# A change to a kernel

A Trainium2 kernel in raw Bass. Each change is traced through the code before it is run; then its result is given, and at the end why.

## The inputs

The reference program's inputs, by name, type and shape:

~~~text
x: float32 [4, 512, 128]
ctx_1024: float32 [4, 154, 128]
mask_Bx1xSxS2_ik1: int32 [4, 1, 512, 154]
L0_attn_Wk: float32 [128, 128]
L0_attn_Wq: float32 [128, 128]
L0_attn_Wv: float32 [128, 128]
L0_xattn_wq: float32 [128, 128]
L0_xattn_bq: float32 [128]
L0_xattn_wk: float32 [128, 128]
L0_xattn_bk: float32 [128]
L0_xattn_wv: float32 [128, 128]
L0_xattn_bv: float32 [128]
L0_xattn_wo: float32 [128, 128]
L0_xattn_bo: float32 [128]
L0_ffn_Wq: float32 [128, 128]
L0_ffn_bq: float32 [128]
L0_ffn_Wk: float32 [128, 128]
L0_ffn_bk: float32 [128]
L0_ffn_Wv: float32 [128, 128]
L0_ffn_bv: float32 [128]
L0_ffn_Wo: float32 [128, 128]
L0_ffn_bo: float32 [128]
L0_ffn_Wg: float32 [128, 8]
L0_ffn_bg: float32 [8]
L0_ffn_W1: float32 [8, 128, 512]
L0_ffn_b1: float32 [8, 512]
L0_ffn_W2: float32 [8, 512, 128]
L0_ffn_b2: float32 [8, 128]
L0_ffn_g1: float32 [128]
L0_ffn_be1: float32 [128]
L0_ffn_g2: float32 [128]
L0_ffn_be2: float32 [128]
~~~

## The kernel

This version passes the check below. Parts that the changes do not touch are left out, as marked.

~~~python
from contextlib import ExitStack
import numpy as np
import concourse.bass as bass
from concourse import mybir
F32 = mybir.dt.float32
F32R = mybir.dt.float32r
BF16 = mybir.dt.bfloat16
I32 = mybir.dt.int32
ALU = mybir.AluOpType
ACT = mybir.ActivationFunctionType
AX = mybir.AxisListType
P = 128
B = 4
S = 512
T = S // P
D = 128
H = 16
DH = D // H
HG = 4
G = H // HG
BLK = P // HG
KC = 154
# ... lines 23 to 29 left out
SCALE_A = float(1.0 / np.sqrt(np.float32(D)))
SCALE_H = float(1.0 / np.sqrt(np.float32(DH)))
ROW_XBQ, ROW_XBK, ROW_FBQ, ROW_FBK, ROW_G1, ROW_BE1 = range(6)
NROWS = 6
COL_FBQR, COL_FBKR = NROWS, NROWS + 1
VEC_XBV, VEC_XBO, VEC_FBV, VEC_FBO, VEC_G2, VEC_BE2, VEC_G1, VEC_BE1 = range(8)
def shape_constants():
# ... lines 37 to 39 left out
    for which, slots in enumerate(((1, 2), (3,), (1, 3), (2,))):
        for g in range(G):
            for hh in range(HG):
                for j in slots:
                    for d in range(DH):
                        sel[which, (HG * g + hh) * DH + d, g, BLK * hh + DH * j + d] = 1
    rep = np.zeros((P, P), np.float32)
    for hh in range(HG):
        for k in range(KT0):
            rep[k, BLK * hh + k] = 1
    rot = np.zeros((P, P), np.float32)
    half = DH // 2
    for h in range(H):
# ... lines 53 to 58 left out
    cos = np.tile(np.cos(emb).T, (H, 1)).astype(np.float32)
    sin = np.tile(np.sin(emb).T, (H, 1)).astype(np.float32)
    misc = np.zeros((P, MISC), np.float32)
    misc[:, 0:T] = -0.5
    misc[::BLK, 4] = 1.0
    misc[:, 8:8 + T * NE] = np.tile(NE - np.arange(NE), T)[None, :]
    misc[:, 40:40 + NE * T] = np.tile(P * np.arange(T), NE)[None, :]
    misc[:, 72:72 + NE * NE] = np.tril(np.ones((NE, NE)), -1).reshape(1, -1)
    misc[:, 136:136 + NT * (NE - 1)] = np.repeat(np.arange(NT), NE - 1)[None, :]
    lt = np.triu(np.ones((P, P), np.float32), 1)
    return dict(eye=eye, tri=tri, lt=lt, sel=sel, rep=rep, rot=rot, cos=cos, sin=sin, misc=misc)
class Own:
    def __init__(self, eng, sem):
        self.eng, self.sem, self.n = eng, sem, 0
    def inc(self, ins):
        self.n += 1
        return ins.then_inc(self.sem, 1)
    def wait(self):
        if self.n:
            self.eng.wait_ge(self.sem, self.n)
H_BANKS, Y_BANK = (6, 5), 7
NEXP = 2 * G * T
# ... lines 81 to 90 stand in the diff
NT = (2 * S + NE * (P - 1)) // P
YG = 4
NG = -(-NT // YG)
WP = 2 * FF + FC
WSLOTS = 5
MISC = 256
TURN_BANKS = (6, 5, 7, 6)
RANK_BANK = 6
OUT_AFTER = 12
W_AHEAD = 2
RANKS_AT = 9
GATE_AT = ((1, 2), (3, 4), (5, 6), (7, 8), (9, 10), (11, 12), (13,), (14,), (15,), (), (16, 17), (18, 19), (20, 21),
           (22, 23), (24,), ())
MOE_GAPS = (("w0", 0), ("w1", 0), ("w2", 0), ("w3", 1), ("w4", 1), ("w5a", 1), ("w5b", 1), ("w6", 0),
            ("o0", 1), ("o1", 1), ("o2", 1), ("o3", 1),
            ("ta", 0), ("tb", 1), ("tc", 1), ("td", 1), ("te", 1), ("tf", 0),
            ("x0", 1), ("x1", 1), ("x2", 1), ("xq", 0))
MOE_FLUSH = ("w6", "o3", "xq")
X_GAP_AT = {1: "x0", 3: "x1", 5: "x2", 7: "xq"}
X_GAPS = tuple(X_GAP_AT.values())
LAST_GAPS = ("ta", "tb", "tc", "td", "te", "tf") + X_GAPS
# ... lines 112 to 122 left out
        return range(NT)
    done = 0
    for name, count in MOE_GAPS:
        n = gap_tiles(name).stop
        upto = n if name in MOE_FLUSH else max(n - 1, done)
        if name == label:
            return range(done, upto)
        done = upto
def gap_groups(label):
    return [i // YG for i in gap_downs(label) if i % YG == YG - 1 or i == NT - 1]
def h_bank(p, i):
    for label in ONE_H_BANK:
        if p < B - 1 and i in gap_tiles(label):
            return H_BANKS[0]
    return H_BANKS[i % 2]
def h_free(p, i):
    return max([j + 1 for j in range(i) if h_bank(p, j) == h_bank(p, i)], default=0)
def rank_bank(p):
    return RANK_BANK if p < B - 1 else 0
def b2_loads(n):
    return sum(min(YG, NT - YG * (m % NG)) for m in range(n % 2, n + 1, 2))
# ... lines 144 to 153 stand in the diff
        def sb(name, shape, dt=F32):
            return stack.enter_context(nc.sbuf_tensor(name, shape, dt))
        def sem(name):
            return stack.enter_context(nc.semaphore(name))
        eye = sb("eye", [P, P])
        eye_r = sb("eye_r", [P, P], F32R)
        eye_b = sb("eye_b", [P, P], BF16)
        tri_b = sb("tri_b", [P, P], BF16)
        sel_r = sb("sel_r", [P, 4, G, P], F32R)
        rep_b = sb("rep_b", [P, P], BF16)
        cos = sb("cos", [P, S])
        sin = sb("sin", [P, S])
        misc = sb("misc", [P, MISC])
        exponent = misc[:, 0:T]
        ones_row = misc[:, 4:5]
        rank = misc[:, 8:8 + T * NE].rearrange("p (t e) -> p t e", t=T)
        full_tiles = misc[:, 40:40 + NE * T].rearrange("p (e j) -> p e j", e=NE)
        lower = misc[:, 72:72 + NE * NE].rearrange("p (e f) -> p e f", e=NE)
        tile_no = misc[:, 136:136 + NT * (NE - 1)].rearrange("p (i e) -> p i e", i=NT)
        lt_b = sb("lt_b", [P, P], BF16)
        ones_b = sb("ones_b", [P, P], BF16)
        euler = sb("euler", [P, T])
        wa = sb("wa", [P, 3, D])
        wx = sb("wx", [P, 4, D])
        wf = sb("wf", [P, 4, D])
        wfr = sb("wfr", [P, 2, D])
        wg = sb("wg", [P, NE])
        wp = sb("wp", [P, WSLOTS, WP])
        b2r = sb("b2r", [P, 2 * YG, D])
        cols = sb("cols", [P, NROWS + 2])
        vecs = sb("vecs", [P, 8, D])
        bg = sb("bg", [P, NE])
        xin = sb("xin", [P, T, D])
        ctx = sb("ctx", [P, 2, D])
# ... lines 188 to 193 left out
        hat1 = sb("hat1", [P, T, D])
        hat3 = sb("hat3", [P, T, D])
        hatT = sb("hatT", [P, S])
        hatT0 = hatT
        va = sb("va", [P, T, D])
# ... lines 199 to 202 left out
        xa = sb("xa", [P, T, D])
        xab = sb("xab", [P, T, D])
# ... lines 205 to 207 left out
        mTt = sb("mTt", [BLK, S], BF16)
        kbd = sb("kbd", [P, G, HG, KC], F32R)
        ktail = sb("ktail", [P, G, P], F32R)
        vx = sb("vx", [P, H, BLK])
        vxt = sb("vxt", [P, G, P])
        pxt = sb("pxt", [P, 2, S])
        kTa, qTa = pxt[:, 0], pxt[:, 1]
# ... lines 215 to 218 left out
        kst = sb("kst", [P, G, S], F32R)
        qst = sb("qst", [P, G, S], F32R)
        q2st = sb("q2st", [P, G, S], F32R)
        nm = sb("nm", [P, T, G, P], F32R)
        px = sb("px", [P, 2, HG, S])
# ... lines 224 to 226 left out
        tri, rows = px[:, 1, 1, 0:P], px[0:NROWS, 1, 1, P:2 * P]
# ... lines 228 to 230 left out
        rs = sb("rs", [P, T, H])
        on = sb("on", [P, T, D])
        onT = sb("onT", [P, S])
        x2 = sb("x2", [P, T, D])
        x2b = sb("x2b", [P, 2, T, D])
        vf = sb("vf", [P, T, H, BLK])
        xn = sb("xn", [P, 2, T, D])
# ... lines 238 to 254 left out
        xs = sb("xs", [P, NT, D])
# ... lines 256 to 258 left out
        yg = sb("yg", [P, 2, T, D])
        outb = yg[:, 1]
        banks = stack.enter_context(nc.psum_tensor("banks", [P, 8, 512], F32))
        bank = [banks[:, i, :] for i in range(8)]
        k = {name: sem(name) for name in (
# ... lines 264 to 268 left out
            "ln_turned0", "ln_turned1", "ln_turned2", "ln_turned3", "ln_T0", "ln_T1", "ln_T2", "ln_T3",
            "a_kq", "a_vp", "a_k", "a_q", "a_v", "a_scores", "a_max", "a_probs", "a_turned", "a_probsT", "a_out",
# ... lines 271 to 275 left out
            "f_proj", "f_vp", "f_rope", "f_full", "f_hi", "f_lo", "f_v", "f_st_mm", "f_qst0", "f_st", "f_s1", "f_max",
            "f_q2_mm", "f_q2", "f_s2", "f_exp", "f_av", "f_ot", "f_ot3",
# ... lines 278 to 288 left out
        def bc(v):
            return vecs[:, v, :].unsqueeze(1).to_broadcast([P, T, D])
        def blk(hh):
            return slice(BLK * hh, BLK * (hh + 1))
        A_BANKS = (1, 1, 2, 0)
        XQ_BANKS = (1, 2, 4, 5)
# ... lines 295 to 300 left out
        def diagonal(hh):
            return kbd[blk(hh), :, hh, :].rearrange("p (b g) k -> p b g k", b=2)
        def key_stacks(hh):
            return banks[blk(hh), 1:3, 0:2 * KC].rearrange("p b (g k) -> p b g k", g=2)
        @block.sync
        def _(sp):
            front_loads = [
                (eye[:], consts["eye"]), (tri, consts["tri"]), (misc[:], consts["misc"]),
                (wa[:, 0, :], w["L0_attn_Wk"]), (wa[:, 1, :], w["L0_attn_Wq"]), (wa[:, 2, :], w["L0_attn_Wv"]),
# ... lines 310 to 320 left out
            for r, n in ((ROW_XBQ, "L0_xattn_bq"), (ROW_XBK, "L0_xattn_bk"), (ROW_FBQ, "L0_ffn_bq"),
                         (ROW_FBK, "L0_ffn_bk"), (ROW_G1, "L0_ffn_g1"), (ROW_BE1, "L0_ffn_be1")):
                loads.append((rows[r:r + 1, :], w[n].rearrange("(a d) -> a d", a=1)))
            for v, n in ((VEC_XBV, "L0_xattn_bv"), (VEC_XBO, "L0_xattn_bo"), (VEC_FBV, "L0_ffn_bv"),
                         (VEC_FBO, "L0_ffn_bo"), (VEC_G2, "L0_ffn_g2"), (VEC_BE2, "L0_ffn_be2"),
                         (VEC_G1, "L0_ffn_g1"), (VEC_BE1, "L0_ffn_be1")):
                loads.append((vecs[:, v, :], w[n].partition_broadcast(P)))
            loads.append((bg[:], w["L0_ffn_bg"].partition_broadcast(P)))
# ... lines 329 to 378 left out
            for dst, src in front_loads:
                sp.dma_start(dst, src).then_inc(k["front_loaded"], 16)
            for dst, src in loads:
                sp.dma_start(dst, src).then_inc(k["loaded"], 16)
# ... lines 383 to 385 left out
            sp.dma_start(xs_dram.rearrange("(p a) d -> p (a d)", p=P),
                         nm[:].bitcast(F32).rearrange("p t g q -> p (t g q)")[:, 0:NT * P]).then_inc(k["xs_zeroed"], 16)
# ... lines 388 to 413 left out
        def _(pool):
            for tile in (kbd, ktail, nm):
# ... lines 416 to 504 left out
        def _(act):
# ... lines 506 to 531 left out
            def a_probs_turned(n):
                if n:
                    act.wait_ge(k["f_av"], T * G * n)
                for t in range(T):
                    act.wait_ge(k["a_turned"], T * n + max(t, 1) + 1)
                    act.activation(pTa[:, t, 0:(t + 1) * P], a_scores(t), ACT.Copy).then_inc(k["a_probsT"], 1)
            def tail(p):
# ... lines 539 to 543 left out
                if ahead:
                    gelus(p - 1, "ta")
                if ahead:
                    gelus(p - 1, "tb")
                if after:
                    act.wait_ge(k["on_turned"], 2 * p + 2)
                    act.activation(onT[:], bank[4], ACT.Copy).then_inc(k["onT_ready"], 1)
                if ahead:
                    act.wait_ge(k["c_turned"], n + 1)
                    act.activation(ctxT[:], bank[0][:, 0:KC], ACT.Copy).then_inc(k["ctxT_ready"], 1)
                    act.wait_ge(k["m_turned"], n + 1)
                    act.activation(mT[:], bank[2].bitcast(BF16)[:, 0:S], ACT.Copy).then_inc(k["mT_ready"], 1)
                    act.activation(mTt[0:KT0, :], bank[2].bitcast(BF16)[0:KT0, S:2 * S], ACT.Copy).then_inc(k["mT_ready"], 1)
# ... lines 557 to 564 left out
                if ahead:
                    act.wait_ge(k["x_kst_mm"], n + 1)
                    for hh in (0, 2):
                        act.activation(diagonal(hh), key_stacks(hh), ACT.Identity,
                                       bias=ones_row[blk(hh), :]).then_inc(k["x_kbd_act"], 1)
                    act.wait_ge(k["ln_turned1"], n + 1)
                    act.activation(hatT[:], bank[4], ACT.Copy).then_inc(k["ln_T1"], 1)
# ... lines 572 to 582 left out
                if ahead:
                    for g in (0, 2):
                        act.wait_ge(k["x_qst_mm"], G * n + g + 1)
                        act.activation(qst[:, g, :], bank[XQ_BANKS[g]], ACT.Copy).then_inc(k["x_qst"], 1)
            def cross(n):
# ... lines 588 to 591 left out
                act.activation(q2st[:, 0, :], bank[XQ2_BANKS[0]], ACT.Copy).then_inc(k["x_q2_act"], 1)
# ... lines 593 to 605 left out
                act.activation(onT[:], bank[0], ACT.Copy).then_inc(k["onT_ready"], 1)
                gelus(p, "w2")
                if p >= 0:
                    tokens_turned(p)
                gelus(p, "w3")
                act.wait_ge(k["ln_turned2"], n + 1)
                act.activation(hatT[:], bank[0], ACT.Copy).then_inc(k["ln_T2"], 1)
                gelus(p, "w4")
                gelus(p, "w5a")
                act.wait_ge(k["f_full"], 2 * n + 1)
                act.activation(qhi[:], rope_f[:, 0, :], ACT.Copy).then_inc(k["f_hi"], 1)
                gelus(p, "w5b")
                act.wait_ge(k["f_full"], 2 * n + 2)
                act.activation(khi[:], rope_f[:, 1, :], ACT.Copy).then_inc(k["f_hi"], 1)
                gelus(p, "w6")
                act.wait_ge(k["f_st_mm"], 2 * G * n + 2)
                act.activation(kst[:, 0, :], bank[ST_BANKS[1]], ACT.Identity, bias=ones_row).then_inc(k["f_st"], 1)
            def self_attention(b):
                def copy_stacks(g):
                    act.wait_ge(k["f_st_mm"], 2 * (G * b + g) + 1)
                    act.activation(qst[:, g, :], bank[ST_BANKS[2 * g]], ACT.Copy).then_inc(k["f_st"], 1)
                    act.wait_ge(k["f_st_mm"], 2 * (G * b + g) + 2)
# ... lines 628 to 634 stand in the diff
                copy_stacks(2)
                gelus(b - 1, "o2")
                gelus(b - 1, "o3")
                copy_q2(0)
                copy_stacks(3)
                for g in range(G):
                    for c in range(T):
                        for i in range(2):
                            act.wait_ge(k["f_s2"], NEXP * b + (g * T + c) * 2 + i + 1)
                            if g * T + c >= 2:
                                act.wait_ge(k["f_av"], T * G * b + g * T + c - 1)
                            act.activation(px[:, c % 2, 2 * i:2 * i + 2, :], banks[:, 4 + 2 * i:6 + 2 * i, :],
# ... lines 647 to 652 stand in the diff
            tail(-1)
            for n in range(B):
                cross(n)
                self_attention(n)
                tail(n)
            for label in LAST_GAPS:
                gelus(B - 2, label)
            tokens_turned(B - 1)
            gelus(B - 1, "all")
        @block.vector
        def _(dve):
            own = Own(dve, k["dve_own"])
            dve.wait_ge(k["front_loaded"], 16 * N_FRONT_LOADS)
            for dst, src in ((eye_r, eye[:]), (eye_b, eye[:]), (tri_b, tri)):
                dve.tensor_copy(dst[:], src).then_inc(k["casts"], 1)
            def ln_stats(n, src):
                for t in range(T):
                    own.inc(dve.bn_stats(stats[:, n, t, :], src[:, t, :]))
            def ln_moments(n):
                own.wait()
                own.inc(dve.tensor_tensor(lnw[:, n, 0, :], stats[:, n, :, 1], stats[:, n, :, 4], ALU.add))
# ... lines 674 to 677 left out
                own.inc(dve.tensor_scalar(lnw[:, n, 4, :], lnw[:, n, 2, :], 1.0 / D, EPS, ALU.mult, ALU.add))
# ... lines 679 to 682 left out
            def ln_rows(n, b, src, dst, ready):
                dve.wait_ge(k[f"ln_rstd{n}"], b + 1)
                for t in range(T):
                    dve.tensor_scalar(dst[:, t, :], src[:, t, :], mean[:, n, t:t + 1], rstd[:, n, t:t + 1],
                                      ALU.subtract, ALU.mult).then_inc(ready, 1)
            def add_biases(p, label):
                if p < 0:
                    return
                for g in gap_groups(label):
# ... lines 692 to 697 left out
                    dve.tensor_tensor(ysb[:, n % 2, 0:width, :], bank[Y_BANK].rearrange("p (j d) -> p j d", d=D)[:, 0:width, :],
                                      b2r[:, YG * (n % 2):YG * (n % 2) + width, :], ALU.add).then_inc(k["y_out"], 1)
            def normalise_heads(t, b, i, heads_bank):
                dve.wait_ge(k["o_turned"], T * (2 * b + i) + t + 1)
                heads = bank[heads_bank].rearrange("p (h c) -> p h c", c=BLK)
                own.inc(dve.reciprocal(rs[:, t, :].unsqueeze(2), heads[:, :, DH:DH + 1]))
                own.wait()
                dve.tensor_tensor(on[:, t, :].rearrange("p (h d) -> p h d", d=DH), heads[:, :, 0:DH],
                                  rs[:, t, :].unsqueeze(2).to_broadcast([P, H, DH]), ALU.mult).then_inc(k["on_ready"], 1)
            def front_copies(b):
                dve.wait_ge(k["ln_turned0"], b + 1)
                dve.tensor_copy(hatT0[:], bank[0]).then_inc(k["ln_T0"], 1)
                dve.wait_ge(k["a_kq"], 2 * b + 1)
                dve.tensor_copy(kTa, bank[1]).then_inc(k["a_k"], 1)
                dve.wait_ge(k["a_kq"], 2 * b + 2)
                dve.tensor_copy(qTa, bank[2]).then_inc(k["a_q"], 1)
                dve.wait_ge(k["a_vp"], b + 1)
                dve.tensor_copy(va[:].rearrange("p t d -> p (t d)"), bank[0]).then_inc(k["a_v"], 1)
# ... lines 716 to 724 left out
            def tail(p):
# ... lines 726 to 733 left out
                if ahead:
                    add_biases(p - 1, "ta")
# ... lines 736 to 738 left out
                if ahead:
                    own.wait()
                    dve.wait_ge(k["a_out"], n + 1)
                    for t in range(T):
                        ins = dve.scalar_tensor_tensor(xa[:, t, :], bank[1][:, t * D:(t + 1) * D], ria[:, t:t + 1],
# ... lines 744 to 763 left out
                if ahead:
                    ln_rows(1, n, xa, hat1, k["ln_hat1"])
                if after:
                    ln_moments(3)
                if ahead:
# ... lines 769 to 771 left out
                    dve.tensor_tensor(vx[:, :, 0:DH], bank[0][:, 160:160 + D].rearrange("p (h d) -> p h d", d=DH),
                                      vecs[:, VEC_XBV, :].rearrange("p (h d) -> p h d", d=DH), ALU.add).then_inc(k["x_v"], 1)
                    for hh in range(HG):
                        p0 = BLK * hh
# ... lines 776 to 782 left out
                if ahead:
                    dve.wait_ge(k["x_kst_mm"], n + 1)
                    for hh in (1, 3):
                        dve.tensor_scalar(diagonal(hh), key_stacks(hh), ones_row[blk(hh), :], None,
# ... lines 787 to 797 left out
                if ahead:
                    for g in (1, 3):
                        dve.wait_ge(k["x_qst_mm"], G * n + g + 1)
                        dve.tensor_copy(qst[:, g, :], bank[XQ_BANKS[g]]).then_inc(k["x_qst"], 1)
# ... lines 802 to 805 left out
            def gate_step(p, i):
# ... lines 807 to 816 left out
                elif i == 2:
                    own.inc(dve.tensor_tensor(flat(3), flat(2), per_token(1), ALU.is_equal))
                elif i == 3:
                    own.inc(dve.tensor_tensor(flat(5), flat(3), rank, ALU.mult))
                elif i == 4:
                    own.inc(dve.reduce_max(gs[:, 2, :], flat(5), AX.X))
                elif i == 5:
                    own.inc(dve.tensor_tensor(flat(6), flat(5), per_token(2), ALU.is_equal))
                elif i == 6:
                    own.inc(dve.scalar_tensor_tensor(flat(8), flat(6), NEG, flat(2), ALU.mult, ALU.add))
                elif i == 7:
                    own.inc(dve.reduce_max(gs[:, 3, :], flat(8), AX.X))
                elif i == 8:
                    dve.tensor_tensor(gs[:, 5, :], gs[:, 3, :], gs[:, 1, :], ALU.subtract).then_inc(k["g_shift"], 1)
                    own.inc(dve.tensor_tensor(flat(4), flat(8), per_token(3), ALU.is_equal))
                elif i == 9:
                    own.inc(dve.tensor_tensor(flat(9), flat(4), rank, ALU.mult))
                elif i == 10:
                    own.inc(dve.reduce_max(gs[:, 4, :], flat(9), AX.X))
                elif i == 11:
                    own.inc(dve.tensor_tensor(flat(7), flat(9), per_token(4), ALU.is_equal))
                elif i == 12:
                    dve.tensor_tensor(marks[:].rearrange("p (t e) -> p t e", e=NE), flat(6), flat(7),
                                      ALU.add).then_inc(k["g_marks"], 1)
                elif i == 13:
                    dve.wait_ge(k["g_exp"], p + 1)
                    own.inc(dve.tensor_scalar(gs[:, 0, :], gs[:, 6, :], 1.0, None, ALU.add))
                elif i == 14:
                    own.inc(dve.reciprocal(gw[:, p % 2, 0, :], gs[:, 0, :]))
                elif i == 15:
                    own.inc(dve.tensor_tensor(gw[:, p % 2, 1, :], gs[:, 6, :], gw[:, p % 2, 0, :], ALU.mult))
                elif i == 16:
# ... lines 849 to 851 left out
                elif i == 17:
                    own.inc(dve.tensor_tensor(over[:], count[:].unsqueeze(2).to_broadcast([P, NE, T]), full_tiles, ALU.is_gt))
                elif i == 18:
                    own.inc(dve.reduce_sum(ntiles[:], over[:], AX.X))
                elif i == 19:
                    own.inc(dve.tensor_tensor(below[:], ntiles[:].unsqueeze(1).to_broadcast([P, NE, NE]), lower, ALU.mult))
                elif i == 20:
                    own.inc(dve.reduce_sum(first[:], below[:], AX.X))
                elif i == 21:
# ... lines 861 to 865 left out
                elif i == 22:
# ... lines 867 to 869 left out
                elif i == 23:
# ... lines 871 to 874 left out
            def end_step(p, i):
# ... lines 876 to 889 left out
                elif i == 1:
# ... lines 891 to 893 left out
            def cross(n):
# ... lines 895 to 897 left out
                for u, (t, g) in enumerate(UNITS):
                    a = PAIRS[u % 3][0]
                    dve.wait_ge(k["x_s1"], len(UNITS) * n + u + 1)
                    dve.tensor_reduce(
                        nm[:, t, g, :].rearrange("p (b h c) -> p b h c", b=2, h=2)[:, :, :, 0],
# ... lines 903 to 909 left out
                for g in range(1, G):
                    dve.wait_ge(k["x_q2_mm"], G * n + g + 1)
                    dve.tensor_copy(q2st[:, g, :], bank[XQ2_BANKS[g]]).then_inc(k["x_q2_dve"], 1)
                dve.wait_ge(k["x_kbd_act"], 2 * (n + 1))
                dve.wait_ge(k["x_kbd_dve"], 2 * (n + 1))
                for hh in range(HG):
                    dve.tensor_copy(ktail[blk(hh), :, BLK * hh:BLK * hh + KT0],
                                    kbd[blk(hh), :, hh, P:KC]).then_inc(k["x_ktail"], 1)
# ... lines 918 to 938 left out
                if n + 1 < B:
                    ln_rows(0, n + 1, xin, hat1, k["ln_hat0"])
                add_biases(p, "w4")
                for i in range(2):
                    dve.wait_ge(k["f_proj"], 4 * n + 2 * i + 1)
                    dve.scalar_tensor_tensor(rope_t[:, 2 * i, :], bank[1 + 2 * i], cols[:, ROW_FBQ + i:ROW_FBQ + i + 1],
                                             cos[:], ALU.add, ALU.mult).then_inc(k["f_rope"], 1)
                    dve.wait_ge(k["f_proj"], 4 * n + 2 * i + 2)
                    dve.scalar_tensor_tensor(rope_t[:, 2 * i + 1, :], bank[2 + 2 * i], cols[:, COL_FBQR + i:COL_FBQR + i + 1],
                                             sin[:], ALU.add, ALU.mult).then_inc(k["f_rope"], 1)
                    dve.wait_ge(k["f_rope"], 2 * (2 * n + i + 1))
                    dve.tensor_tensor(rope_f[:, i, :], rope_t[:, 2 * i, :], rope_t[:, 2 * i + 1, :], ALU.add).then_inc(k["f_full"], 1)
                    dve.wait_ge(k["f_full"], 2 * n + i + 1)
                add_biases(p, "w5a")
                add_biases(p, "w5b")
                for i, hi, lo in ((0, qhi, qlo), (1, khi, klo)):
                    dve.wait_ge(k["f_hi"], 2 * n + i + 1)
                    dve.tensor_tensor(lo[:], rope_f[:, i, :], hi[:], ALU.subtract).then_inc(k["f_lo"], 1)
                dve.wait_ge(k["f_st_mm"], 2 * G * n + 1)
                dve.tensor_copy(qst[:, 0, :], bank[ST_BANKS[0]]).then_inc(k["f_qst0"], 1)
                add_biases(p, "w6")
            def self_attention(b):
# ... lines 961 to 967 stand in the diff
                for label in ("o0", "o1", "o2", "o3"):
                    add_biases(b - 1, label)
                row_maxima(1, 0)
                row_maxima(1, 1)
                dve.wait_ge(k["f_vp"], b + 1)
                dve.tensor_tensor(vf[:].rearrange("p t h c -> p (t h) c")[:, :, 0:DH],
                                  bank[3].rearrange("p (n d) -> p n d", d=DH),
                                  vecs[:, VEC_FBV, :].unsqueeze(1).to_broadcast([P, T, D]).rearrange("p t (h d) -> p t h d", d=DH),
                                  ALU.add).then_inc(k["f_v"], 1)
                for g in range(1, G):
                    for t in range(2 if g == 1 else 1, T):
                        row_maxima(g, t)
                    if g + 1 < G:
                        row_maxima(g + 1, 0)
                if b + 1 < B:
# ... lines 983 to 990 stand in the diff
                    front_maxima(b + 1)
                if b >= 2:
                    end_step(b - 2, 2)
            dve.wait_ge(k["x_loaded"], 16)
            ln_stats(0, xin)
            ln_moments(0)
            ln_rows(0, 0, xin, hat1, k["ln_hat0"])
            front_copies(0)
            front_maxima(0)
            dve.wait_ge(k["loaded"], 16 * N_LOADS)
            for dst, src in ((sel_r, sel), (rep_b, rep), (lt_b, lt)):
                dve.tensor_copy(dst[:], src).then_inc(k["casts"], 1)
            half = DH // 2
            for i in range(2):
                src = wf[:, i, :].rearrange("p (h d) -> p h d", d=DH)
                dst = wfr[:, i, :].rearrange("p (h d) -> p h d", d=DH)
                dve.tensor_scalar(dst[:, :, 0:half], src[:, :, half:DH], -1.0, None, ALU.mult).then_inc(k["casts"], 1)
                dve.tensor_copy(dst[:, :, half:DH], src[:, :, 0:half]).then_inc(k["casts"], 1)
            dve.wait_ge(k["rows_turned"], 1)
            dve.tensor_copy(cols[:, 0:NROWS], bank[3][:, 0:NROWS]).then_inc(k["bias_cols"], 1)
            dve.wait_ge(k["rot_cols"], 1)
            dve.wait_ge(k["zeroed"], 11)
            for hh in range(HG):
                p0 = BLK * hh
# ... lines 1015 to 1040 left out
        def _(pe):
            pe.wait_ge(k["front_loaded"], 16 * N_FRONT_LOADS)
            def keep_warm(n, i):
                for _ in range(n):
                    pe.matmul(bank[i], eye_r[:], sel_r[:, 0].rearrange("p g q -> p (g q)"), start=True, stop=True)
            def turn_tokens(p):
                for g in range(NG):
# ... lines 1048 to 1050 left out
                    if TURN_BANKS[g] in TURN_BANKS[:g]:
                        pe.wait_ge(k["xT_ready"], NG * p + TURN_BANKS.index(TURN_BANKS[g]) + 1)
# ... lines 1053 to 1066 left out
            def down(p, i):
# ... lines 1068 to 1071 left out
                dst = bank[Y_BANK][:, (i % YG) * D:(i % YG + 1) * D]
                for c in range(FC):
                    ins = pe.matmul(dst, hT[:, n % 2, c * P:(c + 1) * P],
                                    wp[:, n % WSLOTS, FF + c * D:FF + (c + 1) * D], start=(c == 0), stop=(c == FC - 1))
                ins.then_inc(k["y_part"], 1)
            def experts(p, label):
                if p < 0:
                    keep_warm(4 * len(gap_tiles(label)), H_BANKS[0])
# ... lines 1080 to 1086 left out
                    down(p, downs[-1])
            def turn_rows(n, b, src, i):
                for t in range(T):
                    pe.wait_ge(k[f"ln_hat{n}"], T * b + t + 1)
                    ins = pe.transpose(bank[i][:, t * P:(t + 1) * P], src[:, t, :], eye[:])
                ins.then_inc(k[f"ln_turned{n}"], 1)
            def turn_heads(t, i):
                for g in range(G):
                    ins = pe.transpose(bank[i][:, g * P:(g + 1) * P], ot[:, g, t * P:(t + 1) * P], eye[:])
                ins.then_inc(k["o_turned"], 1)
            def turn_normalised(b, half, i):
                for t in range(T):
                    pe.wait_ge(k["on_ready"], T * (2 * b + half) + t + 1)
                    ins = pe.transpose(bank[i][:, t * P:(t + 1) * P], on[:, t, :], eye[:])
                ins.then_inc(k["on_turned"], 1)
            def project_heads(b, half, wo, i):
                pe.wait_ge(k["onT_ready"], 2 * b + half + 1)
                for t in range(T):
                    ins = pe.matmul(bank[i][:, t * D:(t + 1) * D], onT[:, t * P:(t + 1) * P], wo, start=True, stop=True)
                ins.then_inc(k["o_proj"], 1)
            def front_keys_queries(b):
# ... lines 1108 to 1123 stand in the diff
                    pe.matmul(dst[:, t * P:n], eye_b[:], tri_b[:], start=False, stop=True,
                              skip_group_check=True).then_inc(k["a_scores"], 1)
            def a_turn(n):
                for t in range(T):
                    pe.wait_ge(k["a_probs"], T * n + max(t, 1) + 1)
                    dst = a_scores(t)
                    for c in range(t + 1):
                        ins = pe.transpose(dst[:, c * P:(c + 1) * P], pa[:, t, c * P:(c + 1) * P], eye[:])
                    ins.then_inc(k["a_turned"], 1)
            def a_sums(n):
                for t in range(T):
                    pe.wait_ge(k["a_probsT"], T * n + max(t, 1) + 1)
                    for c in range(t + 1):
                        ins = pe.matmul(bank[1][:, t * D:(t + 1) * D], pTa[:, t, c * P:(c + 1) * P], va[:, c, :],
                                        start=(c == 0), stop=(c == t))
                ins.then_inc(k["a_out"], 1)
            def x_turn(n):
                pe.wait_ge(k["ctx_loaded"], 32 * (n + 1))
                pe.transpose(bank[0][:, 0:P], ctx[:, 0, :], eye[:])
                pe.transpose(bank[0][:, P:KC], ctx[0:KT0, 1, :], eye[0:KT0, 0:KT0]).then_inc(k["c_turned"], 1)
                pe.wait_ge(k["mb_ready"], n + 1)
# ... lines 1145 to 1149 left out
            def x_keys_values(n):
                pe.wait_ge(k["ctxT_ready"], n + 1)
                pe.matmul(bank[0][:, 0:KC], wx[:, 1, :], ctxT[:], start=True, stop=True)
                pe.matmul(bank[0][:, 160:160 + D], ctxT[:, 0:P], wx[:, 2, :], start=True, stop=True)
                for hh in range(HG):
                    ins = pe.matmul(bank[0][BLK * hh:BLK * hh + KT0, 288:288 + G * DH], ctxT[:, P:KC],
# ... lines 1156 to 1158 left out
            def x_key_stacks(n):
# ... lines 1160 to 1162 left out
                for g in range(G):
                    dst = bank[1 + g // 2][:, (g % 2) * KC:(g % 2 + 1) * KC]
                    pe.matmul(dst, sel_r[:, 2, g, :], khi[:, 0:KC], start=True, stop=False)
                    ins = pe.matmul(dst, sel_r[:, 3, g, :], klo[:, 0:KC], start=False, stop=True)
                ins.then_inc(k["x_kst_mm"], 1)
            def x_query_stacks(n):
# ... lines 1169 to 1171 left out
                for g in range(G):
                    dst = bank[XQ_BANKS[g]]
                    pe.matmul(dst, sel_r[:, 0, g, :], qhi[:], start=True, stop=False)
                    pe.matmul(dst, sel_r[:, 1, g, :], qlo[:], start=False, stop=True).then_inc(k["x_qst_mm"], 1)
# ... lines 1176 to 1180 left out
            def gate_ranks(p):
                pe.wait_ge(k["g_marks"], p + 1)
                dst = bank[rank_bank(p)]
                pe.matmul(dst[:, 0:T * NE], lt_b[:], marks[:], start=True, stop=False, skip_group_check=True)
                for t in range(1, T):
                    pe.matmul(dst[:, t * NE:T * NE], ones_b[:], marks[:, 0:(T - t) * NE], start=False, stop=(t == T - 1),
                              skip_group_check=True)
                pe.matmul(dst[:, T * NE:2 * T * NE], ones_b[:], marks[:], start=True, stop=True,
                          skip_group_check=True).then_inc(k["g_ranks"], 1)
            def tail(p):
# ... lines 1191 to 1196 left out
                if ahead:
                    experts(p - 1, "ta")
# ... lines 1199 to 1225 left out
                if ahead:
                    x_key_stacks(n)
                    turn_rows(1, n, hat1, 4)
                if ahead:
                    experts(p - 1, "te")
                if ahead:
                    pe.wait_ge(k["ln_T1"], n + 1)
                    pe.wait_ge(k["x_v"], (1 + HG) * (n + 1))
                    pe.matmul(bank[0], wx[:, 0, :], hatT[:], start=True, stop=True).then_inc(k["x_qproj"], 1)
                if after:
                    turn_rows(3, p, xn[:, p % 2], 3)
# ... lines 1237 to 1242 left out
            def cross(n):
                p = n - 1
                pe.wait_ge(k["x_qst"], G * (n + 1))
                for u, (t, g) in enumerate(UNITS):
# ... lines 1247 to 1254 left out
                    for h, i in enumerate((a, c)):
                        ins = pe.matmul(bank[i][:, 0:2 * KC], qst[:, g, t * P:(t + 1) * P], kbd[:, g, 2 * h:2 * h + 2, :],
# ... lines 1257 to 1262 left out
                for g in range(G):
                    if g % 2 == 0:
                        pe.wait_ge(k["x_max"], len(UNITS) * n + (14, 15)[g // 2])
                    pe.matmul(bank[XQ2_BANKS[g]], eye_r[:], qst[:, g, :], start=True, stop=False, skip_group_check=True)
                pe.wait_ge(k["x_max"], len(UNITS) * (n + 1))
                for g in range(G):
                    for t in range(T):
                        ins = pe.matmul(bank[XQ2_BANKS[g]][:, t * P:(t + 1) * P], nm[:, t, g, :], eye_r[:], start=False,
                                        stop=(t == T - 1), skip_group_check=True)
                    ins.then_inc(k["x_q2_mm"], 1)
                def x_sums(g):
# ... lines 1274 to 1278 left out
                    elif g < G - 1:
                        pe.wait_ge(k["x_ot"], G * n + g)
                    for hh in range(HG):
                        pe.matmul(acc[blk(hh), :], vx[:, HG * g + hh, :], px[:, g % 2, hh, :], start=True,
# ... lines 1283 to 1285 left out
                for g in range(G):
                    for i in range(2):
                        if g:
                            pe.wait_ge(k["x_exp"], 2 * (G * n + g - 1) + i + 1)
                        elif i:
# ... lines 1291 to 1298 left out
                        for q in range(2):
                            ins = pe.matmul(bank[pair[q]], kbd[:, g, 2 * i + q, 0:P], q2st[:, g, :], start=False,
# ... lines 1301 to 1304 left out
                    else:
                        pe.wait_ge(k["x_ktail"], HG * (n + 1))
                        pe.wait_ge(k["x_q2_dve"], 3 * n + 2)
                    pe.matmul(bank[2], rep_b[0:BLK, :], mTt[:], start=True, stop=False, skip_group_check=True)
                    pe.matmul(bank[2], ktail[:, g, :], q2st[:, g, :], start=False, stop=True,
# ... lines 1310 to 1317 left out
                experts(p, "w1")
                turn_normalised(n, 0, 0)
                experts(p, "w2")
                project_heads(n, 0, wx[:, 3, :], 4)
                if p >= 0:
                    turn_tokens(p)
                experts(p, "w3")
                turn_rows(2, n, hat3, 0)
                experts(p, "w4")
                pe.wait_ge(k["ln_T2"], n + 1)
                for i in range(2):
                    pe.matmul(bank[1 + 2 * i], wf[:, i, :], hatT[:], start=True, stop=True).then_inc(k["f_proj"], 1)
                    pe.matmul(bank[2 + 2 * i], wfr[:, i, :], hatT[:], start=True, stop=True).then_inc(k["f_proj"], 1)
                experts(p, "w5a")
                experts(p, "w5b")
                pe.wait_ge(k["f_lo"], 2 * n + 2)
                for i in range(4):
                    stack_part(n, 0, i)
                experts(p, "w6")
            def stack_part(b, g, i):
                ins = pe.matmul(bank[ST_BANKS[2 * g + i // 2]], sel_r[:, i, g, :], (qhi, qlo, khi, klo)[i][:],
                                start=(i % 2 == 0), stop=(i % 2 == 1))
# ... lines 1340 to 1362 stand in the diff
                                        stop=(t == T - 1), skip_group_check=True)
                    ins.then_inc(k["f_q2_mm"], 1)
                def s2(g, c, i):
                    m = (g * T + c) * 2 + i
                    if m >= 2:
                        pe.wait_ge(k["f_exp"], NEXP * b + m - 1)
                    if i == 0 and (g < G - 1 or b == B - 1):
                        keep_warm(1, 4)
                    for q in range(2):
                        hh = 2 * i + q
                        ins = pe.matmul(bank[4 + hh], kst[blk(hh), g, c * P:(c + 1) * P], q2st[blk(hh), g, :],
                                        start=True, stop=True)
                    ins.then_inc(k["f_s2"], 1)
                def sums_of(m):
                    g, c = divmod(m, T)
                    pe.wait_ge(k["f_exp"], NEXP * b + 2 * (m + 1))
                    if c == 0 and g:
                        pe.wait_ge(k["f_ot"], (G - 1) * b + g)
                    for hh in range(HG):
                        ins = pe.matmul(bank[3][blk(hh), :], vf[:, c, HG * g + hh, :], px[:, c % 2, hh, :],
                                        start=(c == 0), stop=(c == T - 1), skip_group_check=True)
# ... lines 1384 to 1400 left out
                q2(0)
# ... lines 1402 to 1409 left out
                for g in range(G):
                    pe.wait_ge(k["f_q2"], G * b + g + 1)
                    for c in range(T):
                        ga, ta = divmod((g + 1) * T + c + 1, T)
                        for i in range(2):
                            if i and g * T + c == 0:
                                pe.wait_ge(k["f_st"], (2 * G - 1) * (b + 1))
                            s2(g, c, i)
                            if i:
                                if g * T + c == 1:
                                    pe.wait_ge(k["f_v"], b + 1)
                                if g * T + c:
                                    sums_of(g * T + c - 1)
                            if ga < G:
                                s1(ga, ta, 2 * i)
                                s1(ga, ta, 2 * i + 1)
                            if c == T - 1 and i == 0 and g + 1 < G:
                                q2(g + 1)
                            if g * T + c == 0:
                                for t in (2 * i, 2 * i + 1):
                                    ins = pe.matmul(bank[3][:, t * D:(t + 1) * D], hatT[:, t * P:(t + 1) * P],
# ... lines 1431 to 1450 stand in the diff
            pe.transpose(bank[3][:, 0:NROWS], rows, eye[0:NROWS, 0:NROWS]).then_inc(k["rows_turned"], 1)
            pe.wait_ge(k["bias_cols"], 1)
            for i in range(2):
                ins = pe.matmul(bank[4][:, i:i + 1], rot, cols[:, ROW_FBQ + i:ROW_FBQ + i + 1], start=True, stop=True)
            ins.then_inc(k["rot_cols"], 1)
            pe.wait_ge(k["setup_done"], 1)
            tail(-1)
            for n in range(B):
                cross(n)
                self_attention(n)
                tail(n)
            for label in LAST_GAPS:
                experts(B - 2, label)
                if label == "tc":
                    gate_ranks(B - 1)
            turn_tokens(B - 1)
            experts(B - 1, "all")
_WEIGHTS = [
    "L0_attn_Wk", "L0_attn_Wq", "L0_attn_Wv", "L0_xattn_wq", "L0_xattn_bq", "L0_xattn_wk", "L0_xattn_bk",
    "L0_xattn_wv", "L0_xattn_bv", "L0_xattn_wo", "L0_xattn_bo", "L0_ffn_Wq", "L0_ffn_bq", "L0_ffn_Wk",
    "L0_ffn_bk", "L0_ffn_Wv", "L0_ffn_bv", "L0_ffn_Wo", "L0_ffn_bo", "L0_ffn_Wg", "L0_ffn_bg",
    "L0_ffn_b2", "L0_ffn_g1", "L0_ffn_be1", "L0_ffn_g2", "L0_ffn_be2",
]
def kernel(**inputs):
# ... lines 1475 to 1479 left out
    def given(name, a):
        a = np.ascontiguousarray(a)
        arrays[f"in_{name}"] = a
        return nc.dram_tensor(f"in_{name}", a.shape, _mybir.dt.from_np(a.dtype), kind="ExternalInput").ap()
# ... lines 1484 to 1488 left out
    experts = given("experts", np.concatenate([
        inputs["L0_ffn_W1"],
        np.asarray(inputs["L0_ffn_W2"]).reshape(NE, FC, P, D).transpose(0, 2, 1, 3).reshape(NE, P, FF),
        np.asarray(inputs["L0_ffn_b1"]).reshape(NE, FC, P).transpose(0, 2, 1)], axis=2))
    tokens = nc.dram_tensor("expert_tokens", (NT * P, D), F32, kind="Internal").ap()
    rows = [nc.dram_tensor(f"expert_rows{i}", (NT * P, D), F32, kind="Internal").ap() for i in range(2)]
    out = nc.dram_tensor("out_0", (B, S, D), F32, kind="ExternalOutput").ap()
    build(nc, x, ctx, mask, w, consts, experts, tokens, rows, out)
    r = _run(nc, [arrays], core_ids=[0])
    return r.results[0]["out_0"]
~~~

## The check

Each version is built for the chip and then run in the instruction-level simulator with its race detector on. The run must end, and the outputs must be finite and agree with the reference within bounds. A version can fail by a data race, a semaphore race, a deadlock, NaN or inf, wrong values, a read of memory that it has not written, or a refusal by the build. The simulator fills memory that was never written with NaN and refuses most reads of bytes that still belong to an earlier tile. The race detector takes semaphore waits and drains, with what follows from them, as order. Queue order serves between TensorE's matmuls and transposes, except in the row-tile case below; on another engine it does not order a compute instruction's write after an earlier compute instruction's read, whatever the distance. It also counts as data races, when nothing orders them, two engines on one PSUM bank and 32-partition quadrant, reads included; two matmuls from different row tiles of one tiling mode into one bank and quadrant; and two Pool instructions in which different Q7 cores both read or both write the same 16 partitions, the cores being counted from each operand's start partition. A wait on an engine's compute instruction covers its earlier compute instructions. Most reads of SBUF or PSUM bytes last written under another tensor's name are refused, padding included.

## Change 1, to the kernel above

~~~diff
--- before.py
+++ after.py
@@ -81,10 +81,23 @@
 PAIRS = ((0, 1), (4, 5), (2, 3))
 UNITS = [(t, g) for t in range(T) for g in range(G)]
 RING = 3
-RING_ORDER = [(0, t, hh) for t in range(T) for hh in range(HG)]
-for _g in range(G):
-    _next = [(_g + 1, t, hh) for t in range(T) for hh in range(HG) if _g + 1 < G]
-    RING_ORDER += _next[:2] + [(_g,)] + _next[2:]
+FRONT_AT = {(0, 1): "rows", (1, 0): "keys", (1, 1): "queries", (1, 2): "values"}
+def ring_order(front):
+    order = [(0, t, hh) for t in range(T) for hh in range(HG)]
+    order += [(1, 0, 0), (1, 0, 1), "q2 0", (1, 0, 2), (1, 0, 3)]
+    for g in range(G):
+        for c in range(T):
+            ga, ta = divmod((g + 1) * T + c + 1, T)
+            if ga < G:
+                order += [(ga, ta, 0), (ga, ta, 1)]
+            if c == T - 1 and g + 1 < G:
+                order.append(f"q2 {g + 1}")
+            if ga < G:
+                order += [(ga, ta, 2), (ga, ta, 3)]
+            if front and (g, c) in FRONT_AT:
+                order.append(FRONT_AT[g, c])
+    return order
+RINGS = [ring_order(b + 1 < B) for b in range(B)]
 ST_BANKS = (3, 4, 5, 3, 4, 5, 6, 7)
 N_FRONT_LOADS = 6
 N_LOADS = 15 + 6 + 9
@@ -144,10 +157,8 @@
 TILES_BEFORE_F = gap_tiles("o3").stop
 GROUPS_BEFORE_F = TILES_BEFORE_F // YG
 assert GROUPS_BEFORE_F * YG == TILES_BEFORE_F
-def s1_bank(g, t, hh):
-    return RING_ORDER.index((g, t, hh)) % RING
-def q2_bank(g):
-    return RING_ORDER.index((g,)) % RING
+def ring_bank(b, what):
+    return RINGS[b].index(what) % RING
 def build(nc, x, ctx_in, mask, w, consts, experts_in, xs_dram, ys_dram, out):
     stack = ExitStack()
     with stack:
@@ -628,7 +639,21 @@
                     act.activation(kst[:, g, :], bank[ST_BANKS[2 * g + 1]], ACT.Identity, bias=ones_row).then_inc(k["f_st"], 1)
                 def copy_q2(g):
                     act.wait_ge(k["f_q2_mm"], G * b + g + 1)
-                    act.activation(q2st[:, g, :], bank[q2_bank(g)], ACT.Copy).then_inc(k["f_q2"], 1)
+                    act.activation(q2st[:, g, :], bank[ring_bank(b, f"q2 {g}")], ACT.Copy).then_inc(k["f_q2"], 1)
+                def copy_front(what):
+                    src = bank[ring_bank(b, what)]
+                    if what == "rows":
+                        act.wait_ge(k["ln_turned0"], b + 2)
+                        act.activation(hatT0[:], src, ACT.Copy).then_inc(k["ln_T0"], 1)
+                    elif what == "keys":
+                        act.wait_ge(k["a_kq"], 2 * b + 3)
+                        act.activation(kTa, src, ACT.Copy).then_inc(k["a_k"], 1)
+                    elif what == "queries":
+                        act.wait_ge(k["a_kq"], 2 * b + 4)
+                        act.activation(qTa, src, ACT.Copy).then_inc(k["a_q"], 1)
+                    else:
+                        act.wait_ge(k["a_vp"], b + 2)
+                        act.activation(va[:].rearrange("p t d -> p (t d)"), src, ACT.Copy).then_inc(k["a_v"], 1)
                 gelus(b - 1, "o0")
                 gelus(b - 1, "o1")
                 copy_stacks(1)
@@ -647,6 +672,8 @@
                                            ACT.Exp, scale=SCALE_H).then_inc(k["f_exp"], 1)
                             if c == T - 1 and i == 0 and g + 1 < G:
                                 copy_q2(g + 1)
+                            if i == 0 and b + 1 < B and (g, c - 1) in FRONT_AT:
+                                copy_front(FRONT_AT[g, c - 1])
                         if g and c == 0:
                             act.wait_ge(k["f_av"], T * G * b + g * T)
                             act.activation(ot[:, g - 1, :], bank[3], ACT.Copy).then_inc(k["f_ot"], 1)
@@ -961,7 +988,7 @@
                 def row_maxima(g, t):
                     for hh in range(HG):
                         dve.wait_ge(k["f_s1"], H * T * b + (g * T + t) * HG + hh + 1)
-                        dve.tensor_reduce(nm[:, t, g, BLK * hh:BLK * hh + 1], bank[s1_bank(g, t, hh)],
+                        dve.tensor_reduce(nm[:, t, g, BLK * hh:BLK * hh + 1], bank[ring_bank(b, (g, t, hh))],
                                           AX.X, ALU.max, negate=True).then_inc(k["f_max"], 1)
                 for t in range(T):
                     row_maxima(0, t)
@@ -983,8 +1010,6 @@
                     mask_bias(b + 1)
                 if b >= 2:
                     end_step(b - 2, 0)
-                if b + 1 < B:
-                    front_copies(b + 1)
                 if b >= 2:
                     end_step(b - 2, 1)
                 if b + 1 < B:
@@ -1108,16 +1133,15 @@
                 pe.wait_ge(k["ln_T0"], b + 1)
                 for i in range(2):
                     pe.matmul(bank[1 + i], wa[:, i, :], hatT0[:], start=True, stop=True).then_inc(k["a_kq"], 1)
-            def front_values(b):
-                for t in range(T):
-                    ins = pe.matmul(bank[0][:, t * D:(t + 1) * D], hatT0[:, t * P:(t + 1) * P], wa[:, 2, :], start=True, stop=True)
+            def front_values(b, i):
+                for t in range(T):
+                    ins = pe.matmul(bank[i][:, t * D:(t + 1) * D], hatT0[:, t * P:(t + 1) * P], wa[:, 2, :], start=True, stop=True)
                 ins.then_inc(k["a_vp"], 1)
-            def front_scores(b):
+            def front_scores(b, tiles=range(T)):
                 pe.wait_ge(k["a_k"], b + 1)
                 pe.wait_ge(k["a_q"], b + 1)
-                for t in range(T):
-                    if t == 3:
-                        pe.wait_ge(k["a_v"], b + 1)
+                pe.wait_ge(k["a_v"], b + 1)
+                for t in tiles:
                     dst = a_scores(t)
                     n = (t + 1) * P
                     pe.matmul(dst, qTa[:, t * P:(t + 1) * P], kTa[:, 0:n], start=True, stop=True)
@@ -1340,23 +1364,46 @@
                 if i % 2:
                     ins.then_inc(k["f_st_mm"], 1)
             def self_attention(b):
-                def wait_slot(c):
-                    if c >= RING:
-                        step = RING_ORDER[c - RING]
-                        if len(step) == 1:
-                            pe.wait_ge(k["f_q2"], G * b + step[0] + 1)
-                        else:
-                            g, t, hh = step
-                            pe.wait_ge(k["f_max"], H * T * b + (g * T + t) * HG + hh + 1)
+                def wait_slot(what):
+                    c = RINGS[b].index(what) - RING
+                    if c < 0:
+                        return
+                    last = RINGS[b][c]
+                    if last == "rows":
+                        pe.wait_ge(k["ln_T0"], b + 2)
+                    elif last == "keys":
+                        pe.wait_ge(k["a_k"], b + 2)
+                    elif last == "queries":
+                        pe.wait_ge(k["a_q"], b + 2)
+                    elif last == "values":
+                        pe.wait_ge(k["a_v"], b + 2)
+                    elif last[0] == "q":
+                        pe.wait_ge(k["f_q2"], G * b + int(last[3:]) + 1)
+                    else:
+                        g, t, hh = last
+                        pe.wait_ge(k["f_max"], H * T * b + (g * T + t) * HG + hh + 1)
+                def front_part(what):
+                    i = ring_bank(b, what)
+                    wait_slot(what)
+                    if what == "rows":
+                        turn_rows(0, b + 1, hat1, i)
+                        return
+                    pe.wait_ge(k["ln_T0"], b + 2)
+                    if what == "keys":
+                        pe.matmul(bank[i], wa[:, 0, :], hatT0[:], start=True, stop=True).then_inc(k["a_kq"], 1)
+                    elif what == "queries":
+                        pe.matmul(bank[i], wa[:, 1, :], hatT0[:], start=True, stop=True).then_inc(k["a_kq"], 1)
+                    else:
+                        front_values(b + 1, i)
                 def s1(g, t, hh):
-                    wait_slot(RING_ORDER.index((g, t, hh)))
-                    pe.matmul(bank[s1_bank(g, t, hh)], qst[blk(hh), g, t * P:(t + 1) * P], kst[blk(hh), g, :],
+                    wait_slot((g, t, hh))
+                    pe.matmul(bank[ring_bank(b, (g, t, hh))], qst[blk(hh), g, t * P:(t + 1) * P], kst[blk(hh), g, :],
                               start=True, stop=True).then_inc(k["f_s1"], 1)
                 def q2(g):
-                    wait_slot(RING_ORDER.index((g,)))
+                    wait_slot(f"q2 {g}")
                     pe.wait_ge(k["f_max"], H * T * b + (g + 1) * H)
-                    dst = bank[q2_bank(g)]
-                    keep_warm(1, q2_bank(g))
+                    dst = bank[ring_bank(b, f"q2 {g}")]
+                    keep_warm(1, ring_bank(b, f"q2 {g}"))
                     pe.matmul(dst, eye_r[:], qst[:, g, :], start=True, stop=False, skip_group_check=True)
                     for t in range(T):
                         ins = pe.matmul(dst[:, t * P:(t + 1) * P], nm[:, t, g, :], eye_r[:], start=False,
@@ -1431,20 +1478,17 @@
                                                     wf[:, 2, :], start=True, stop=True)
                                 if i:
                                     ins.then_inc(k["f_vp"], 1)
-                        if g == G - 1 and b + 1 < B:
-                            if c == 0:
-                                pe.wait_ge(k["f_max"], H * T * (b + 1))
-                                turn_rows(0, b + 1, hat1, 0)
-                            elif c == 1:
-                                front_keys_queries(b + 1)
-                            elif c == 2:
-                                front_values(b + 1)
-                            else:
-                                front_scores(b + 1)
+                        if b + 1 < B:
+                            if (g, c) in FRONT_AT:
+                                front_part(FRONT_AT[g, c])
+                            elif g == G - 1 and c < T - 1:
+                                if c == 0:
+                                    pe.wait_ge(k["f_max"], H * T * (b + 1))
+                                front_scores(b + 1, ((0, 1), (2,), (3,))[c])
                 sums_of(G * T - 1)
             turn_rows(0, 0, hat1, 0)
             front_keys_queries(0)
-            front_values(0)
+            front_values(0, 0)
             pe.wait_ge(k["casts"], 3)
             front_scores(0)
             pe.wait_ge(k["loaded"], 16 * N_LOADS)
~~~

### Trace

1. Hunks in the diff's order:
 - Constants: `RING_ORDER` becomes `RINGS[b]`, with "rows", "keys", "queries" and "values" inserted for b < 3 and q2 entries as strings.
 - `ring_bank(b, what)` replaces `s1_bank` and `q2_bank`; banks 0 to 2.
 - ACT: `copy_q2` uses the new bank; new `copy_front` writes hatT0, kTa, qTa and va and increments ln_T0, a_k, a_q and a_v.
 - ACT loop: `copy_front` is called at i == 0 of the c that follows a FRONT_AT slot.
 - DVE: `row_maxima` uses the new bank; `front_copies(b + 1)` is removed.
 - PE: `front_values(b, i)`; `front_scores` takes tiles and waits for a_v first.
 - PE: `wait_slot`, `front_part`, `s1` and `q2` work by ring entry.
 - PE loop: front parts at (0,1), (1,0), (1,1), (1,2); scores at g = 3, c = 0 to 2.

2. Ring positions for b = 0, by hand.
 - Group 0: 0 to 15. Then (1,0,0) = 16, (1,0,1) = 17, "q2 0" = 18, (1,0,2) = 19, (1,0,3) = 20.
 - g = 0: c = 0 gives (1,1,*) = 21..24. c = 1 gives (1,2,*) = 25..28, "rows" = 29. c = 2 gives (1,3,*) = 30..33. c = 3 gives 34, 35, "q2 1" = 36, 37, 38.
 - g = 1: c = 0 gives 39..42, "keys" = 43. c = 1 gives 44..47, "queries" = 48. c = 2 gives (2,3,*) = 49..52, "values" = 53. c = 3 gives (3,0,0) = 54, (3,0,1) = 55, "q2 2" = 56, then 57, 58.
 - g = 2: 59..70, and "q2 3" = 71, because ga = 4 at c = 3.
 The banks are rows 2, keys 1, queries 0, values 2, "q2 2" 2, "q2 3" 2.

3. Does the PE issue in that order? For each i the loop calls `s2`, then `s1(ga, ta, 2 * i)` and `s1(ga, ta, 2 * i + 1)`, then `q2(g + 1)` when `c == T - 1 and i == 0`. The front part comes after both i. This is the list's order. The prologue lines that issue the first 21 entries are partly left out.

4. Can the hatT overwrite by "rows" hit the values projection of this layer? That projection reads `hatT[:, t * P:(t + 1) * P]` at g*T + c == 0. `turn_rows(0, b + 1, hat1, i)` is issued at (0,1), later on the PE. The copy waits for `k["ln_turned0"], b + 2`. The Trainium skill's TensorE page says matmuls start and complete in program order, so this wait covers the reads. Closed.

5. kTa and qTa lie in pxt, read by the PE in cross(b). `act.wait_ge(k["a_kq"], 2 * b + 3)` is met by a later PE matmul, so those reads are finished. va was last read by `a_sums`, in an earlier tail; the a_vp wait covers it. Closed as far as the printed views go.

6. ln_T0, a_k, a_q and a_v are now incremented by DVE once (b = 0) and by ACT afterwards. Can the increments swap? ACT's ln_T0 increment needs ln_turned0 >= 2. The PE reaches that transpose only after `front_scores(0)` waited for a_k, a_q and a_v >= 1, and after ln_T0 >= 1. The order is fixed.

7. Slot waits behind each front entry, b = 0.
 - "rows" (29) is reused by 32 = (1,3,2), issued at (0,2), i = 1. It waits for ln_T0 >= 2. ACT copies rows at (0,2), i = 0, after the exp of f_s2 index 4. The PE has already issued that s2. No cycle.
 - "keys" (43) is reused by 46 = (2,2,2), issued at (1,1), i = 1. ACT copies at (1,1), i = 0. No cycle.
 - "queries" (48) is reused by 51 = (2,3,2), issued at (1,2), i = 1. ACT copies at (1,2), i = 0. No cycle.
 - "values" (53) is reused by 56 = "q2 2". This one is issued at (1,3), i = 0, half a step earlier than the others, so it needs its own trace.

8. PE at (1,3), i = 0: `s2(1, 3, 0)`, sums not yet, `s1(3,0,0)` waits for entry 51's f_max, and `s1(3,0,1)` for entry 52's. Both come from DVE `row_maxima` and can be met. Then `q2(2)` runs `wait_slot("q2 2")`: c = 56 - 3 = 53, last = "values", so `pe.wait_ge(k["a_v"], b + 2)`, that is a_v >= 2. Only the DVE's `front_copies(0)` has incremented a_v so far, to 1. `front_copies(b + 1)` is gone from DVE, so the second increment must come from ACT.

9. ACT at (1,3), i = 0: it waits for f_s2, does the exp, then
 `if c == T - 1 and i == 0 and g + 1 < G: copy_q2(g + 1)`
 and only after it
 `if i == 0 and b + 1 < B and (g, c - 1) in FRONT_AT: copy_front(...)`, with (1,2) = "values".
 `copy_q2(2)` begins with `act.wait_ge(k["f_q2_mm"], G * b + g + 1)`, which is f_q2_mm >= 3.

10. Can f_q2_mm reach 3 another way? Each `q2(g)` increments once, after its four t matmuls. `q2(0)` and `q2(1)` give 2. The third comes from `q2(2)`, which stands behind the PE's a_v >= 2 wait. The a_v increment stands behind ACT's f_q2_mm >= 3 wait. Both streams run in program order, so neither wait can be passed. The cycle is closed: PE waits for ACT's values copy, ACT waits for PE's q2(2).

11. Does `q2 1` meet the same shape? "q2 1" = 36 waits for entry 33 = (1,3,3), a DVE f_max. It does not. "q2 3" = 71 waits for 68 = (3,3,1), also DVE. Only "q2 2" closes a cycle.

12. Remaining place: scores at g = 3. Banks 1, 1, 2, 0 are free by f_max >= 64(b + 1), f_q2 >= 4b + 4 at the top of g = 3, and the a_k, a_q and a_v waits. This would hold, but it is never reached.

13. Weighing: the printed lines before (1,3) show no race, unwritten read or illegal operand; ACT reads PSUM and writes SBUF, which is allowed. The hold-up of steps 8 to 10 happens on every schedule, already in batch 0. The forecast is that execution stops with PE at a_v >= 2 and ACT at f_q2_mm >= 3.

Verdict before the run: it deadlocks (chance of passing: 2 in 100).

### Result

The version deadlocked.

~~~text
DeadlockException: Deadlock detected!
simulate(): machine quiescent with 23 timeline(s) still parked — deadlock:
  core 0 I-102: parked on SemWait { wait: SyncWait { sync_type: semaphore, id: 145, ant_name: Some("a_done"), wait_mode: sem_ge_imm, wait_value: Some(2), wait_reg: None }, receive_overhead_ns: 0 }
  core 0 I-1578: parked on SemWait { wait: SyncWait { sync_type: semaphore, id: 113, ant_name: Some("ln_var1"), wait_mode: sem_ge_imm, wait_value: Some(2), wait_reg: None }, receive_overhead_ns: 35 }
  core 0 I-2027: parked on SemWait { wait: SyncWait { sync_type: semaphore, id: 195, ant_name: Some("f_q2_mm"), wait_mode: sem_ge_imm, wait_value: Some(3), wait_reg: None }, receive_overhead_ns: 8 }
  core 0 I-3435: parked on SemWait { wait: SyncWait { sync_type: semaphore, id: 193, ant_name: Some("f_s1"), wait_mode: sem_ge_imm, wait_value: Some(51), wait_reg: None }, receive_overhead_ns: 7 }
[cut]
~~~

## Trying a fix

Steps 8 to 10 found it: I-2027, parked on f_q2_mm at 3, is ACT's `copy_q2(2)`. DVE's f_s1 wait at 51 is s1(3,0,2), issued behind `q2(2)`. The PE wait lies in the cut part. The values copy must precede `copy_q2(2)`.

~~~diff
--- before.py
+++ after.py
@@ -671,8 +671,8 @@
                             act.activation(px[:, c % 2, 2 * i:2 * i + 2, :], banks[:, 4 + 2 * i:6 + 2 * i, :],
                                            ACT.Exp, scale=SCALE_H).then_inc(k["f_exp"], 1)
+                            if i == 0 and b + 1 < B and (g, c - 1) in FRONT_AT:
+                                copy_front(FRONT_AT[g, c - 1])
                             if c == T - 1 and i == 0 and g + 1 < G:
                                 copy_q2(g + 1)
-                            if i == 0 and b + 1 < B and (g, c - 1) in FRONT_AT:
-                                copy_front(FRONT_AT[g, c - 1])
                         if g and c == 0:
                             act.wait_ge(k["f_av"], T * G * b + g * T)
~~~

At (1,3), ACT now waits only for a_vp, which the PE issued at (1,2) behind a DVE maximum. Its a_v increment frees `q2(2)`, and `copy_q2(2)` follows. No count or bank changes, and no other place calls both copies. The risk is what the stop hid: the early scores at g = 3, and a left-out DVE or SP line that relied on the removed `front_copies`. The printed waits cover the rest, so a pass is likely. Chance of passing: 82 in 100.

The patched version passed the check.

The pass confirms that `copy_front` before `copy_q2` cures the cycle; the patched version was not run on a chip. It adds no wait and keeps the whole change. The forecast's "ACT now waits only for a_vp" holds for the values copy alone: at (1, 3), i = 0, ACT also waits for f_s2 and f_av before its exp.

## Why change 1 failed

The deciding rule comes from the code: each stream meets its waits in program order. Before the change, every q2 slot followed a score entry that DVE freed through f_max, and the front copies stood on DVE, so no front copy stood behind a `copy_q2` in one engine's stream. A chip would hang too (not run); the Trainium skill's hang page lists unsatisfiable semaphore waits as a usual cause.

The trace in hindsight. The forecast was right, and steps 8 to 10 decided it. Recounted, positions 29, 43, 48, 53, 56 and 71 and their banks 2, 1, 0, 2, 2, 2 hold, as do entries 32, 46 and 51 in step 7. Step 5 rested on left-out lines for who reads pxt and where `a_sums` is called; step 12 on the body of `a_scores`; step 3 on part of the prologue. The pass of the patched version settles these doubts for the simulator only.

To carry over. When a ring slot's evacuation moves to another engine's in-order stream, check for each later user of that slot that the evacuation stands in that stream before any wait that only the later user, or work issued behind it, can satisfy.
